# A change to a kernel

A Trainium2 kernel in raw Bass. Each change is traced through the code before it is run; then its result is given, and at the end why.

## The inputs

From the reference program:

~~~python
kernel_name = 'mk_cond_resid_d2_seqx_r4_254f24'
~~~

The reference program's inputs, by name, type and shape:

~~~text
x: float32 [32, 256, 256]
cond_1024: float32 [32, 256]
L0_cond_weight_matrix: float32 [512, 256]
L0_cond_W_proj: float32 [256, 256]
L0_cond_b_proj: float32 [256]
L1_cond_Wq1: float32 [256, 256]
L1_cond_bq1: float32 [256]
L1_cond_Wq2: float32 [256, 256]
L1_cond_bq2: float32 [256]
L1_cond_Wk1: float32 [256, 256]
L1_cond_bk1: float32 [256]
L1_cond_Wk2: float32 [256, 256]
L1_cond_bk2: float32 [256]
L1_cond_Wv: float32 [512, 256]
L1_cond_bv: float32 [256]
L1_cond_alpha: float32 []
~~~

## The kernel

This version passes the check below.

~~~python
from contextlib import ExitStack
import concourse.bass as bass
from concourse import mybir
ALU = mybir.AluOpType
ACT = mybir.ActivationFunctionType
AX = mybir.AxisListType
F32 = mybir.dt.float32
F32R = mybir.dt.float32r
P = 128
def build(nc, x_columns, we_rows, wu_rows, wp_rows, wq1_rows, wk1_rows, wq2_columns, wk2_columns, wv1_rows, wv2_rows,
          cond_columns, bias_columns, alpha, out):
    B, _, DT, S = x_columns.shape
    D = DT * P
    ST = S // P
    SCALE = float(D) ** -0.5
    assert DT == 2 and ST == 2 and B >= 8
    BROW = {n: i for i, n in enumerate(("bp", "bq1", "bk1", "bq2", "bk2", "bv"))}
    VN = D + 2
    NX, NO, NP, NV = 4, 3, 3, 3
    with ExitStack() as ctx:
        def sb(name, shape, dt=F32):
            return ctx.enter_context(nc.sbuf_tensor(name, shape, dt))
        def ps(name, shape):
            return ctx.enter_context(nc.psum_tensor(name, shape, F32))
        def sem(name):
            return ctx.enter_context(nc.semaphore(name))
        we_in = sb("we_in", [P, DT, D])
        wu_in = sb("wu_in", [P, DT, D])
        wp_in = sb("wp_in", [P, DT, D])
        wq1_in = sb("wq1_in", [P, DT, D])
        wk1_in = sb("wk1_in", [P, DT, D])
        wq2T_in = sb("wq2T_in", [P, DT, D])
        wk2T_in = sb("wk2T_in", [P, DT, D + 1])
        wv1_in = sb("wv1_in", [P, DT, D])
        wv2_in = sb("wv2_in", [P, DT, D])
        alpha_in = sb("alpha_in", [P, 1])
        condT = sb("condT", [P, DT, B])
        biasT = sb("biasT", [P, DT, len(BROW)])
        ident = sb("ident", [P, P])
        ones = sb("ones", [P, P])
        zeros = sb("zeros", [P, DT, S])
        warm = sb("warm", [P, 2])
        w_h = sb("w_h", [P, DT, D], F32R)
        w_l = sb("w_l", [P, DT, D], F32R)
        h_h = sb("h_h", [P, DT, D], F32R)
        h_l = sb("h_l", [P, DT, D], F32R)
        wv_h = sb("wv_h", [P, DT, VN], F32R)
        wv_l = sb("wv_l", [P, DT, VN], F32R)
        uT = sb("uT", [P, DT, B])
        rT = sb("rT", [P, DT, B])
        h0T = sb("h0T", [P, DT])
        q1T = sb("q1T", [P, DT, B])
        heads = sb("heads", [P, DT, B])
        bb = sb("bb", [P, DT, 1])
        cT = sb("cT", [P, DT, B])
        rowT = sb("rowT", [P, DT, B])
        c0_col = sb("c0_col", [P, 1])
        a1_neg = sb("a1_neg", [P, B])
        a1_diff = sb("a1_diff", [P, B])
        a1_exp = sb("a1_exp", [P, B])
        a1_sum = sb("a1_sum", [P, B])
        a1_rec = sb("a1_rec", [P, B])
        alpha_p1 = sb("alpha_p1", [P, B])
        neg_alpha_p1 = sb("neg_alpha_p1", [P, B])
        a_row_sum = sb("a_row_sum", [P, B])
        x_col = sb("x_col", [P, NX, DT, S])
        x_h = sb("x_h", [P, 2, DT, S], F32R)
        x_l = sb("x_l", [P, 2, DT, S], F32R)
        x1_h = sb("x1_h", [P, 2, DT, S], F32R)
        x1_l = sb("x1_l", [P, 2, DT, S], F32R)
        t_h = sb("t_h", [P, 2, DT, S], F32R)
        t_l = sb("t_l", [P, 2, DT, S], F32R)
        v_h = sb("v_h", [P, NV, ST, D], F32R)
        v_l = sb("v_l", [P, NV, ST, D], F32R)
        neg_max = sb("neg_max", [P, ST])
        neg_top = sb("neg_top", [P, ST])
        exp_bias = sb("exp_bias", [P, ST])
        e_nat = sb("e_nat", [P, ST, S])
        den = sb("den", [P, ST])
        r_den = sb("r_den", [P, ST])
        a_nat = sb("a_nat", [P, ST, S])
        a_h = sb("a_h", [P, 2, ST, S], F32R)
        a_l = sb("a_l", [P, 2, ST, S], F32R)
        o_sb = sb("o_sb", [P, NO, DT, S])
        o_ps = ps("o_ps", [P, NP, DT, S])
        t_ps = ps("t_ps", [P, DT, S])
        s_ps = ps("s_ps", [P, ST, S])
        at_ps = ps("at_ps", [P, ST, S])
        v_ps = ps("v_ps", [P, ST, 512])
        ld = {n: sem("ld_" + n) for n in ("we", "wu", "wp", "wq1", "wk1", "wq2", "wk2", "wv1", "wv2", "cond", "bias", "alpha")}
        x_loaded = [sem(f"x_loaded{n}") for n in range(NX)]
        o_stored = [sem(f"o_stored{n}") for n in range(NO)]
        ident_zero = sem("ident_zero")
        ident_made = sem("ident_made")
        ones_made = sem("ones_made")
        zeros_made = sem("zeros_made")
        pad_made = sem("pad_made")
        prep_pe = {n: sem("pe_" + n) for n in ("u", "r", "h", "h0", "heads", "sums")}
        prep_sb = {n: sem("sb_" + n) for n in ("w", "wh", "wl", "u", "r", "hh", "hl", "bb", "h0", "c0", "vh", "vl", "w2h", "w2l", "q1", "heads",
                                               "a1_neg", "sums", "a1_exp", "a1_sum", "a1_rec", "alpha_p1", "p1_columns", "a_row_sum",
                                               "c", "c_scaled", "rowT")}
        xh_done, xs_done = sem("xh_done"), sem("xs_done")
        x1_done, x1h_done, x1l_done = sem("x1_done"), sem("x1h_done"), sem("x1l_done")
        t_done, th_done, tl_done = sem("t_done"), sem("th_done"), sem("tl_done")
        v_done, vh_done, vl_done = sem("v_done"), sem("vh_done"), sem("vl_done")
        s_done, max_done, top_done, bias_done = sem("s_done"), sem("max_done"), sem("top_done"), sem("bias_done")
        e_done, rden_done, a_done = sem("e_done"), sem("rden_done"), sem("a_done")
        at_done, ah_done, al_done = sem("at_done"), sem("ah_done"), sem("al_done")
        av_done, o_done = sem("av_done"), sem("o_done")
        def pieces(bank):
            flat = bank.rearrange("p t n -> p (t n)")
            return [flat[:, n:n + DT * B].rearrange("p (t b) -> p t b", t=DT) for n in range(0, 512, DT * B)]
        u_ps = pieces(s_ps[:])[0]
        r_ps, q1_ps, k1_ps, c_ps = pieces(at_ps[:])[:4]
        sums_ps = at_ps[:].rearrange("p t n -> p (t n)")[:, 8 * B:9 * B]
        h0_ps = t_ps[:, :, 0:1]
        c0_ps = t_ps[:, 0, 1:2]
        def bias_of(name, t):
            return biasT[:, t, BROW[name]:BROW[name] + 1]
        block = ctx.enter_context(nc.Block())
        WARM_UP = 14
        @block.sync
        def _(sp):
            def load(j):
                if j >= NX:
                    sp.wait_ge(xs_done, j - NX + 1)
                sp.dma_start(x_col[:, j % NX], x_columns[j]).then_inc(x_loaded[j % NX], 16)
            load(0)
            sp.dma_start(we_in[:], we_rows).then_inc(ld["we"], 16)
            sp.dma_start(wk2T_in[:], wk2_columns).then_inc(ld["wk2"], 16)
            sp.dma_start(wq2T_in[:], wq2_columns).then_inc(ld["wq2"], 16)
            load(1)
            sp.dma_start(wv2_in[:], wv2_rows).then_inc(ld["wv2"], 16)
            sp.dma_start(wq1_in[:], wq1_rows).then_inc(ld["wq1"], 16)
            sp.dma_start(wk1_in[:], wk1_rows).then_inc(ld["wk1"], 16)
            load(2)
            sp.dma_start(wv1_in[:], wv1_rows).then_inc(ld["wv1"], 16)
            sp.dma_start(alpha_in[:], alpha.rearrange("(a n) -> a n", a=1).to_broadcast([P, 1])).then_inc(ld["alpha"], 16)
            load(3)
            for j in range(B):
                if j + NX < B:
                    load(j + NX)
                sp.wait_ge(o_done, j + 1)
                sp.dma_start(out[j], o_sb[:, j % NO]).then_inc(o_stored[j % NO], 16)
            for n in range(NO):
                sp.wait_ge(o_stored[n], 16 * len(range(n, B, NO)))
        @block.gpsimd
        def _(pool):
            nc.gpsimd.memset(ident[:], 0.0).then_inc(ident_zero, 1)
            pool.wait_ge(ident_zero, 1)
            nc.gpsimd.affine_select(out=ident[:], in_=ident[:], compare_op=ALU.not_equal, fill=1.0,
                                    base=0, pattern=[[-1, P]], channel_multiplier=1).then_inc(ident_made, 1)
            nc.gpsimd.memset(zeros[:], 0.0).then_inc(zeros_made, 1)
            nc.gpsimd.memset(ones[:], 1.0).then_inc(ones_made, 1)
            pool.wait_ge(zeros_made, 1)
            for j in range(B):
                pool.wait_ge(x_loaded[j % NX], 16 * (j // NX + 1))
                if j >= 2:
                    pool.wait_ge(x1_done, j - 1)
                nc.gpsimd.tensor_tensor(x_h[:, j % 2], x_col[:, j % NX], zeros[:], ALU.add).then_inc(xh_done, 1)
                pool.wait_ge(xh_done, j + 1)
                nc.gpsimd.tensor_tensor(x_l[:, j % 2], x_col[:, j % NX], x_h[:, j % 2].bitcast(F32), ALU.subtract).then_inc(xs_done, 1)
                if j == 0:
                    nc.gpsimd.memset(wv_h[:, :, D:VN].bitcast(F32), 0.0)
                    nc.gpsimd.memset(wv_l[:, :, D:VN].bitcast(F32), 0.0).then_inc(pad_made, 1)
        @block.tensor
        def _(pe):
            mm = nc.tensor.matmul
            def vector_product(dst, w, vT):
                for t in range(DT):
                    for c in range(DT):
                        last = mm(dst[:, t, :], w[:, c, t * P:(t + 1) * P], vT[:, c, :], start=(c == 0), stop=(c == DT - 1))
                return last
            def split_product(dst, terms, start=True):
                for n, (l, r) in enumerate(terms):
                    last = mm(dst, l, r, start=(start and n == 0), stop=(n == len(terms) - 1), skip_group_check=True)
                return last
            def rows_of_x1(i):
                n = i % 2
                for t in range(DT):
                    c0 = slice(t * P, (t + 1) * P)
                    last = split_product(o_ps[:, i % NP, t, :],
                                         [(w_h[:, c, c0], x_h[:, n, c, :]) for c in range(DT)]
                                         + [(w_l[:, c, c0], x_h[:, n, c, :]) for c in range(DT)]
                                         + [(w_h[:, c, c0], x_l[:, n, c, :]) for c in range(DT)], start=(t == 0))
                last.then_inc(x1_done, 1)
            def queries(i):
                n = i % 2
                for e in range(DT):
                    c0 = slice(e * P, (e + 1) * P)
                    last = split_product(t_ps[:, e, :],
                                         [(h_h[:, c, c0], x1_h[:, n, c, :]) for c in range(DT)]
                                         + [(h_l[:, c, c0], x1_h[:, n, c, :]) for c in range(DT)]
                                         + [(h_h[:, c, c0], x1_l[:, n, c, :]) for c in range(DT)])
                last.then_inc(t_done, 1)
            def values(i):
                n = i % 2
                for k in range(ST):
                    c0 = slice(k * P, (k + 1) * P)
                    last = split_product(v_ps[:, k, 0:VN],
                                         [(x1_h[:, n, c, c0], wv_h[:, c, :]) for c in range(DT)]
                                         + [(x1_h[:, n, c, c0], wv_l[:, c, :]) for c in range(DT)]
                                         + [(x1_l[:, n, c, c0], wv_h[:, c, :]) for c in range(DT)])
                last.then_inc(v_done, 1)
            def scores(i):
                n = i % 2
                pe.wait_ge(th_done, i + 1)
                for s in range(ST):
                    c0 = slice(s * P, (s + 1) * P)
                    split_product(s_ps[:, s, :],
                                  [(t_h[:, n, c, c0], x1_h[:, n, c, :]) for c in range(DT)]
                                  + [(t_h[:, n, c, c0], x1_l[:, n, c, :]) for c in range(DT)], start=(s == 0))
                pe.wait_ge(tl_done, i + 1)
                for s in range(ST):
                    c0 = slice(s * P, (s + 1) * P)
                    last = split_product(s_ps[:, s, :], [(t_l[:, n, c, c0], x1_h[:, n, c, :]) for c in range(DT)], start=False)
                last.then_inc(s_done, 1)
            def transposes(i):
                pe.wait_ge(al_done, i)
                pe.wait_ge(a_done, i + 1)
                for k in range(ST):
                    for s in range(ST):
                        last = nc.tensor.transpose(at_ps[:, k, s * P:(s + 1) * P], a_nat[:, s, k * P:(k + 1) * P], ident[:])
                last.then_inc(at_done, 1)
            def mix(i):
                n, m = i % 2, i % NV
                pe.wait_ge(vl_done, i + 1)
                pe.wait_ge(ah_done, i + 1)
                for t in range(DT):
                    c0 = slice(t * P, (t + 1) * P)
                    split_product(o_ps[:, i % NP, t, :],
                                  [(v_h[:, m, k, c0], a_h[:, n, k, :]) for k in range(ST)]
                                  + [(v_l[:, m, k, c0], a_h[:, n, k, :]) for k in range(ST)], start=False)
                pe.wait_ge(al_done, i + 1)
                for t in range(DT):
                    c0 = slice(t * P, (t + 1) * P)
                    last = split_product(o_ps[:, i % NP, t, :], [(v_h[:, m, k, c0], a_l[:, n, k, :]) for k in range(ST)], start=False)
                last.then_inc(av_done, 1)
            pe.wait_ge(ident_made, 1)
            for n in range(WARM_UP):
                nc.tensor.transpose(v_ps[:, 1, 0:P], ident[:], ident[:])
            pe.wait_ge(ld["cond"], 16)
            pe.wait_ge(ld["wp"], 16)
            vector_product(u_ps, wp_in, condT).then_inc(prep_pe["u"], 1)
            pe.wait_ge(prep_sb["u"], 1)
            pe.wait_ge(ld["wu"], 16)
            vector_product(r_ps, wu_in, uT).then_inc(prep_pe["r"], 1)
            pe.wait_ge(prep_sb["wh"], 1)
            pe.wait_ge(prep_sb["wl"], 1)
            pe.wait_ge(xs_done, 1)
            rows_of_x1(0)
            pe.wait_ge(ld["wq2"], 16)
            pe.wait_ge(ld["wk2"], 16)
            for t in range(DT):
                for c in range(DT):
                    last = mm(v_ps[:, t, 0:D + 1], wq2T_in[:, c, t * P:(t + 1) * P], wk2T_in[:, c, :], start=(c == 0), stop=(c == DT - 1))
                last.then_inc(prep_pe["h"], 1)
            pe.wait_ge(ld["bias"], 16)
            vector_product(h0_ps, wk2T_in, biasT[:, :, BROW["bq2"]:BROW["bq2"] + 1])
            pe.wait_ge(ones_made, 1)
            pe.wait_ge(prep_sb["bb"], 1)
            for c in range(DT):
                last = mm(c0_ps, ones[:], bb[:, c, :], start=(c == 0), stop=(c == DT - 1))
            last.then_inc(prep_pe["h0"], 1)
            pe.wait_ge(prep_sb["hh"], DT)
            pe.wait_ge(prep_sb["hl"], DT)
            pe.wait_ge(prep_sb["c0"], 1)
            pe.wait_ge(x1l_done, 1)
            queries(0)
            pe.wait_ge(xs_done, 2)
            rows_of_x1(1)
            pe.wait_ge(pad_made, 1)
            for n in ("vh", "vl", "w2h", "w2l"):
                pe.wait_ge(prep_sb[n], 1)
            values(0)
            scores(0)
            pe.wait_ge(prep_sb["r"], 1)
            pe.wait_ge(ld["wq1"], 16)
            vector_product(q1_ps, wq1_in, condT)
            pe.wait_ge(ld["wk1"], 16)
            vector_product(k1_ps, wk1_in, condT).then_inc(prep_pe["heads"], 1)
            pe.wait_ge(x1l_done, 2)
            queries(1)
            pe.wait_ge(prep_sb["heads"], 1)
            for c in range(DT):
                mm(sums_ps, ones[:], heads[:, c, :], start=(c == 0), stop=(c == DT - 1))
            pe.wait_ge(ld["wv1"], 16)
            vector_product(c_ps, wv1_in, condT).then_inc(prep_pe["sums"], 1)
            pe.wait_ge(xs_done, 3)
            rows_of_x1(2)
            pe.wait_ge(vl_done, 1)
            values(1)
            pe.wait_ge(prep_sb["c"], 1)
            transposes(0)
            for i in range(1, B - 2):
                scores(i)
                mix(i - 1)
                pe.wait_ge(x1l_done, i + 2)
                queries(i + 1)
                pe.wait_ge(xs_done, i + 3)
                pe.wait_ge(o_done, i)
                rows_of_x1(i + 2)
                pe.wait_ge(vl_done, i + 1)
                values(i + 1)
                transposes(i)
            scores(B - 2)
            pe.wait_ge(x1l_done, B)
            queries(B - 1)
            pe.wait_ge(vl_done, B - 1)
            values(B - 1)
            pe.wait_ge(e_done, B - 1)
            scores(B - 1)
            transposes(B - 2)
            mix(B - 3)
            mix(B - 2)
            transposes(B - 1)
            mix(B - 1)
        @block.scalar
        def _(act):
            copy, activation = nc.scalar.copy, nc.scalar.activation
            act.dma_start(wp_in[:], wp_rows).then_inc(ld["wp"], 16)
            act.dma_start(condT[:], cond_columns).then_inc(ld["cond"], 16)
            act.dma_start(biasT[:], bias_columns).then_inc(ld["bias"], 16)
            act.dma_start(wu_in[:], wu_rows).then_inc(ld["wu"], 16)
            act.wait_ge(ident_made, 1)
            activation(warm[:, 0:1], ident[:, 0:1], ACT.Gelu)
            act.wait_ge(prep_sb["w"], 1)
            copy(w_h[:], we_in[:]).then_inc(prep_sb["wh"], 1)
            act.wait_ge(prep_pe["u"], 1)
            act.wait_ge(ld["bias"], 16)
            for t in range(DT):
                last = activation(uT[:, t, :], u_ps[:, t, :], ACT.Gelu, bias=bias_of("bp", t))
            last.then_inc(prep_sb["u"], 1)
            activation(warm[:, 1:2], ident[:, 0:1], ACT.Exp)
            def x1_high(i):
                act.wait_ge(x1_done, i + 1)
                for t in range(DT):
                    last = activation(x1_h[:, i % 2, t, :], o_ps[:, i % NP, t, :], ACT.Identity, bias=rT[:, t, i:i + 1])
                last.then_inc(x1h_done, 1)
            def t_high(i):
                act.wait_ge(t_done, i + 1)
                for e in range(DT):
                    last = activation(t_h[:, i % 2, e, :], t_ps[:, e, :], ACT.Identity, bias=h0T[:, e:e + 1])
                last.then_inc(th_done, 1)
            def v_high(i):
                act.wait_ge(v_done, i + 1)
                copy(v_h[:, i % NV], v_ps[:, :, 0:D]).then_inc(vh_done, 1)
            def a_high(i):
                act.wait_ge(at_done, i + 1)
                copy(a_h[:, i % 2], at_ps[:]).then_inc(ah_done, 1)
            def exponent(i):
                act.wait_ge(bias_done, i + 1)
                for s in range(ST):
                    last = activation(e_nat[:, s, :], s_ps[:, s, :], ACT.Exp, bias=exp_bias[:, s:s + 1],
                                      accum_out=den[:, s:s + 1])
                last.then_inc(e_done, 1)
            def normalise(i):
                act.wait_ge(rden_done, i + 1)
                for s in range(ST):
                    last = activation(a_nat[:, s, :], e_nat[:, s, :], ACT.Identity, bias=neg_alpha_p1[:, i:i + 1],
                                      scale=r_den[:, s:s + 1])
                last.then_inc(a_done, 1)
            act.wait_ge(prep_sb["r"], 1)
            x1_high(0)
            for t in range(DT):
                act.wait_ge(prep_pe["h"], t + 1)
                activation(h_h[:, t, :], v_ps[:, t, 0:D], ACT.Copy, scale=SCALE).then_inc(prep_sb["hh"], 1)
            act.wait_ge(pad_made, 1)
            activation(wv_h[:, :, D:D + 1], v_ps[:, :, D:D + 1], ACT.Copy, scale=SCALE).then_inc(prep_sb["w2h"], 1)
            act.wait_ge(ld["wv2"], 16)
            copy(wv_h[:, :, 0:D], wv2_in[:]).then_inc(prep_sb["vh"], 1)
            act.wait_ge(prep_sb["h0"], 1)
            t_high(0)
            x1_high(1)
            v_high(0)
            exponent(0)
            t_high(1)
            act.wait_ge(prep_sb["sums"], 1)
            activation(a1_exp[:], a1_diff[:], ACT.Exp).then_inc(prep_sb["a1_exp"], 1)
            x1_high(2)
            act.wait_ge(prep_sb["p1_columns"], 1)
            normalise(0)
            for i in range(1, B - 1):
                a_high(i - 1)
                v_high(i)
                exponent(i)
                t_high(i + 1)
                normalise(i)
                if i + 2 < B:
                    x1_high(i + 2)
            v_high(B - 1)
            a_high(B - 2)
            exponent(B - 1)
            normalise(B - 1)
            a_high(B - 1)
        @block.vector
        def _(dve):
            tt, ts, stt = nc.vector.tensor_tensor, nc.vector.tensor_scalar, nc.vector.scalar_tensor_tensor
            def x1_low(i):
                dve.wait_ge(x1h_done, i + 1)
                for t in range(DT):
                    last = stt(out=x1_l[:, i % 2, t, :], in0=o_ps[:, i % NP, t, :], scalar=rT[:, t, i:i + 1],
                               in1=x1_h[:, i % 2, t, :].bitcast(F32), op0=ALU.add, op1=ALU.subtract)
                last.then_inc(x1l_done, 1)
            def t_low(i):
                dve.wait_ge(th_done, i + 1)
                for e in range(DT):
                    last = stt(out=t_l[:, i % 2, e, :], in0=t_ps[:, e, :], scalar=h0T[:, e:e + 1],
                               in1=t_h[:, i % 2, e, :].bitcast(F32), op0=ALU.add, op1=ALU.subtract)
                last.then_inc(tl_done, 1)
            def v_low(i):
                dve.wait_ge(vh_done, i + 1)
                tt(v_l[:, i % NV], v_ps[:, :, 0:D], v_h[:, i % NV].bitcast(F32), ALU.subtract).then_inc(vl_done, 1)
            def a_low(i):
                dve.wait_ge(ah_done, i + 1)
                tt(a_l[:, i % 2], at_ps[:], a_h[:, i % 2].bitcast(F32), ALU.subtract).then_inc(al_done, 1)
            def maximum(i):
                dve.wait_ge(s_done, i + 1)
                nc.vector.tensor_reduce(neg_max[:], s_ps[:], AX.X, ALU.max, negate=True).then_inc(max_done, 1)
            def exponent_bias(i):
                shift = v_ps[:, :, D:D + 1].rearrange("p s o -> p (s o)")
                dve.wait_ge(vh_done, i + 1)
                dve.wait_ge(max_done, i + 1)
                stt(out=neg_top[:], in0=neg_max[:], scalar=c0_col[:], in1=shift, op0=ALU.subtract, op1=ALU.subtract).then_inc(top_done, 1)
                dve.wait_ge(top_done, i + 1)
                stt(out=exp_bias[:], in0=neg_top[:], scalar=c0_col[:], in1=shift, op0=ALU.add, op1=ALU.add).then_inc(bias_done, 1)
            def denominator(i):
                dve.wait_ge(e_done, i + 1)
                nc.vector.reciprocal(r_den[:], den[:]).then_inc(rden_done, 1)
            def output(i):
                dve.wait_ge(av_done, i + 1)
                if i >= NO:
                    dve.wait_ge(o_stored[i % NO], 16 * (i // NO))
                tt(o_sb[:, i % NO], o_ps[:, i % NP], rowT[:, :, i:i + 1].to_broadcast([P, DT, S]), ALU.add).then_inc(o_done, 1)
            dve.wait_ge(ident_made, 1)
            dve.wait_ge(ld["we"], 16)
            for t in range(DT):
                block_t = we_in[:, t, t * P:(t + 1) * P]
                last = tt(block_t, block_t, ident[:], ALU.add)
            last.then_inc(prep_sb["w"], 1)
            dve.wait_ge(prep_sb["wh"], 1)
            tt(w_l[:], we_in[:], w_h[:].bitcast(F32), ALU.subtract).then_inc(prep_sb["wl"], 1)
            dve.wait_ge(ld["bias"], 16)
            tt(bb[:], biasT[:, :, BROW["bq2"]:BROW["bq2"] + 1], biasT[:, :, BROW["bk2"]:BROW["bk2"] + 1], ALU.mult).then_inc(prep_sb["bb"], 1)
            dve.wait_ge(prep_pe["r"], 1)
            nc.vector.tensor_copy(rT[:], r_ps).then_inc(prep_sb["r"], 1)
            x1_low(0)
            dve.wait_ge(prep_sb["hh"], DT)
            dve.wait_ge(prep_sb["w2h"], 1)
            for t in range(DT):
                stt(out=h_l[:, t, :], in0=v_ps[:, t, 0:D], scalar=SCALE, in1=h_h[:, t, :].bitcast(F32),
                    op0=ALU.mult, op1=ALU.subtract).then_inc(prep_sb["hl"], 1)
            stt(out=wv_l[:, :, D:D + 1], in0=v_ps[:, :, D:D + 1], scalar=SCALE, in1=wv_h[:, :, D:D + 1].bitcast(F32),
                op0=ALU.mult, op1=ALU.subtract).then_inc(prep_sb["w2l"], 1)
            dve.wait_ge(prep_pe["h0"], 1)
            ts(h0T[:].rearrange("p (t o) -> p t o", o=1), h0_ps, SCALE, None, ALU.mult).then_inc(prep_sb["h0"], 1)
            ts(c0_col[:], c0_ps, SCALE, None, ALU.mult).then_inc(prep_sb["c0"], 1)
            dve.wait_ge(prep_sb["vh"], 1)
            tt(wv_l[:, :, 0:D], wv2_in[:], wv_h[:, :, 0:D].bitcast(F32), ALU.subtract).then_inc(prep_sb["vl"], 1)
            t_low(0)
            x1_low(1)
            def heads_of_cond():
                dve.wait_ge(prep_pe["heads"], 1)
                for t in range(DT):
                    last = ts(q1T[:, t, :], q1_ps[:, t, :], bias_of("bq1", t), None, ALU.add)
                last.then_inc(prep_sb["q1"], 1)
                dve.wait_ge(prep_sb["q1"], 1)
                for t in range(DT):
                    last = stt(out=heads[:, t, :], in0=k1_ps[:, t, :], scalar=bias_of("bk1", t), in1=q1T[:, t, :],
                               op0=ALU.add, op1=ALU.mult)
                last.then_inc(prep_sb["heads"], 1)
            def uniform_softmax():
                dve.wait_ge(prep_pe["sums"], 1)
                ts(a1_neg[:], sums_ps, -SCALE, None, ALU.mult).then_inc(prep_sb["a1_neg"], 1)
                dve.wait_ge(prep_sb["a1_neg"], 1)
                stt(out=a1_diff[:], in0=sums_ps, scalar=SCALE, in1=a1_neg[:], op0=ALU.mult, op1=ALU.add)\
                    .then_inc(prep_sb["sums"], 1)
                for t in range(DT):
                    last = ts(cT[:, t, :], c_ps[:, t, :], bias_of("bv", t), None, ALU.add)
                last.then_inc(prep_sb["c"], 1)
            def p1_columns():
                dve.wait_ge(prep_sb["a1_exp"], 1)
                ts(a1_sum[:], a1_exp[:], float(S), None, ALU.mult).then_inc(prep_sb["a1_sum"], 1)
                dve.wait_ge(prep_sb["a1_sum"], 1)
                nc.vector.reciprocal(a1_rec[:], a1_sum[:]).then_inc(prep_sb["a1_rec"], 1)
                dve.wait_ge(prep_sb["a1_rec"], 1)
                dve.wait_ge(ld["alpha"], 16)
                stt(out=alpha_p1[:], in0=a1_exp[:], scalar=alpha_in[:], in1=a1_rec[:], op0=ALU.mult, op1=ALU.mult)\
                    .then_inc(prep_sb["alpha_p1"], 1)
                dve.wait_ge(prep_sb["alpha_p1"], 1)
                ts(neg_alpha_p1[:], alpha_p1[:], -1.0, None, ALU.mult).then_inc(prep_sb["p1_columns"], 1)
                ts(a_row_sum[:], alpha_p1[:], -float(S), 1.0, ALU.mult, ALU.add).then_inc(prep_sb["a_row_sum"], 1)
            def rows():
                dve.wait_ge(prep_sb["a_row_sum"], 1)
                dve.wait_ge(prep_sb["c"], 1)
                for t in range(DT):
                    last = tt(cT[:, t, :], cT[:, t, :], a_row_sum[:], ALU.mult)
                last.then_inc(prep_sb["c_scaled"], 1)
                dve.wait_ge(prep_sb["c_scaled"], 1)
                tt(rowT[:], cT[:], rT[:], ALU.add).then_inc(prep_sb["rowT"], 1)
            maximum(0)
            dve.wait_ge(prep_sb["c0"], 1)
            exponent_bias(0)
            v_low(0)
            heads_of_cond()
            denominator(0)
            uniform_softmax()
            t_low(1)
            p1_columns()
            x1_low(2)
            for i in range(1, B - 1):
                a_low(i - 1)
                maximum(i)
                exponent_bias(i)
                if i == 1:
                    rows()
                    dve.wait_ge(prep_sb["rowT"], 1)
                if i < B - 2:
                    output(i - 1)
                v_low(i)
                denominator(i)
                t_low(i + 1)
                if i + 2 < B:
                    x1_low(i + 2)
            v_low(B - 1)
            maximum(B - 1)
            exponent_bias(B - 1)
            a_low(B - 2)
            denominator(B - 1)
            output(B - 3)
            output(B - 2)
            a_low(B - 1)
            output(B - 1)
_BIASES = ["L0_cond_b_proj", "L1_cond_bq1", "L1_cond_bk1", "L1_cond_bq2", "L1_cond_bk2", "L1_cond_bv"]
def _rows(a):
    return a.reshape(a.shape[0] // P, P, a.shape[1]).transpose(1, 0, 2)
def _columns(a):
    return _rows(a.T)
def kernel(**inputs):
    import numpy as _np
    import concourse.bacc as _bacc
    from concourse import mybir as _mybir
    from concourse.bass_utils import run_bass_kernel_spmd as _run
    nc = _bacc.Bacc("TRN2", target_bir_lowering=False, num_devices=1)
    arrays, args = {}, []
    given = {name: _np.asarray(a) for name, a in inputs.items()}
    x = given["x"]
    b, s, d = x.shape
    wul, wv = given["L0_cond_weight_matrix"], given["L1_cond_Wv"]
    laid_out = {
        "x_columns": x.reshape(b, s, d // P, P).transpose(0, 3, 2, 1),
        "we_rows": _rows(wul[d:]),
        "wu_rows": _rows(wul[:d]),
        "wp_rows": _rows(given["L0_cond_W_proj"]),
        "wq1_rows": _rows(given["L1_cond_Wq1"]),
        "wk1_rows": _rows(given["L1_cond_Wk1"]),
        "wq2_columns": _columns(given["L1_cond_Wq2"]),
        "wk2_columns": _columns(_np.concatenate([given["L1_cond_Wk2"], given["L1_cond_bk2"][None, :]], axis=0)),
        "wv1_rows": _rows(wv[:d]),
        "wv2_rows": _rows(wv[d:]),
        "cond_columns": _columns(given["cond_1024"]),
        "bias_columns": _columns(_np.stack([given[name] for name in _BIASES])),
        "alpha": given["L1_cond_alpha"],
    }
    for name, a in laid_out.items():
        a = _np.ascontiguousarray(a)
        arrays[f"in_{name}"] = a
        args.append(nc.dram_tensor(f"in_{name}", a.shape, _mybir.dt.from_np(a.dtype), kind="ExternalInput").ap())
    out = nc.dram_tensor("out_0", (b, P, d // P, s), _mybir.dt.float32, kind="ExternalOutput").ap()
    build(nc, *args, out)
    r = _run(nc, [arrays], core_ids=[0])
    return r.results[0]["out_0"].transpose(0, 3, 2, 1).reshape(b, s, d)
~~~

## The check

Each version is built for the chip and then run in the instruction-level simulator with its race detector on. The run must end, and the outputs must be finite and agree with the reference within bounds. A version can fail by a data race, a semaphore race, a deadlock, NaN or inf, wrong values, a read of memory that it has not written, or a refusal by the build. The simulator fills memory that was never written with NaN and refuses most reads of bytes that still belong to an earlier tile.

## Change 1, to the kernel above

~~~diff
--- before.py
+++ after.py
@@ -50,8 +50,7 @@
         rT = sb("rT", [P, DT, B])
         h0T = sb("h0T", [P, DT])
         q1T = sb("q1T", [P, DT, B])
-        heads = sb("heads", [P, DT, B])
-        bb = sb("bb", [P, DT, 1])
+        heads = sb("heads", [P, DT, B + 1])
         cT = sb("cT", [P, DT, B])
         rowT = sb("rowT", [P, DT, B])
         c0_col = sb("c0_col", [P, 1])
@@ -96,7 +95,7 @@
         zeros_made = sem("zeros_made")
         pad_made = sem("pad_made")
         prep_pe = {n: sem("pe_" + n) for n in ("u", "r", "h", "h0", "heads", "sums")}
-        prep_sb = {n: sem("sb_" + n) for n in ("w", "wh", "wl", "u", "r", "hh", "hl", "bb", "h0", "c0", "vh", "vl", "w2h", "w2l", "q1", "heads",
+        prep_sb = {n: sem("sb_" + n) for n in ("w", "wh", "wl", "u", "r", "hh", "hl", "h0", "c0", "vh", "vl", "w2h", "w2l", "q1", "heads",
                                                "a1_neg", "sums", "a1_exp", "a1_sum", "a1_rec", "alpha_p1", "p1_columns", "a_row_sum",
                                                "c", "c_scaled", "rowT")}
         xh_done, xs_done = sem("xh_done"), sem("xs_done")
@@ -106,25 +105,28 @@
         s_done, max_done, top_done, bias_done = sem("s_done"), sem("max_done"), sem("top_done"), sem("bias_done")
         e_done, rden_done, a_done = sem("e_done"), sem("rden_done"), sem("a_done")
         at_done, ah_done, al_done = sem("at_done"), sem("ah_done"), sem("al_done")
+        a2_done, ah2_done = sem("a2_done"), sem("ah2_done")
         av_done, o_done = sem("av_done"), sem("o_done")
         def pieces(bank):
             flat = bank.rearrange("p t n -> p (t n)")
             return [flat[:, n:n + DT * B].rearrange("p (t b) -> p t b", t=DT) for n in range(0, 512, DT * B)]
         u_ps = pieces(s_ps[:])[0]
         r_ps, q1_ps, k1_ps, c_ps = pieces(at_ps[:])[:4]
-        sums_ps = at_ps[:].rearrange("p t n -> p (t n)")[:, 8 * B:9 * B]
-        h0_ps = t_ps[:, :, 0:1]
-        c0_ps = t_ps[:, 0, 1:2]
+        sums_ps = at_ps[:].rearrange("p t n -> p (t n)")[:, 8 * B:9 * B + 1]
+        h0_ps = pieces(s_ps[:])[1][:, :, 0:1]
+        last_ps = (at_ps[:, 0, :], t_ps[:, 0, :])
         def bias_of(name, t):
             return biasT[:, t, BROW[name]:BROW[name] + 1]
         block = ctx.enter_context(nc.Block())
-        WARM_UP = 14
+        WARM_UP = 7
         @block.sync
         def _(sp):
             def load(j):
                 if j >= NX:
                     sp.wait_ge(xs_done, j - NX + 1)
                 sp.dma_start(x_col[:, j % NX], x_columns[j]).then_inc(x_loaded[j % NX], 16)
+            sp.dma_start(wp_in[:], wp_rows).then_inc(ld["wp"], 16)
+            sp.dma_start(wu_in[:], wu_rows).then_inc(ld["wu"], 16)
             load(0)
             sp.dma_start(we_in[:], we_rows).then_inc(ld["we"], 16)
             sp.dma_start(wk2T_in[:], wk2_columns).then_inc(ld["wk2"], 16)
@@ -133,17 +135,21 @@
             sp.dma_start(wv2_in[:], wv2_rows).then_inc(ld["wv2"], 16)
             sp.dma_start(wq1_in[:], wq1_rows).then_inc(ld["wq1"], 16)
             sp.dma_start(wk1_in[:], wk1_rows).then_inc(ld["wk1"], 16)
+            sp.dma_start(wv1_in[:], wv1_rows).then_inc(ld["wv1"], 16)
             load(2)
-            sp.dma_start(wv1_in[:], wv1_rows).then_inc(ld["wv1"], 16)
             sp.dma_start(alpha_in[:], alpha.rearrange("(a n) -> a n", a=1).to_broadcast([P, 1])).then_inc(ld["alpha"], 16)
             load(3)
-            for j in range(B):
+            for j in range(B - 1):
                 if j + NX < B:
                     load(j + NX)
                 sp.wait_ge(o_done, j + 1)
                 sp.dma_start(out[j], o_sb[:, j % NO]).then_inc(o_stored[j % NO], 16)
+            for t in range(DT):
+                sp.wait_ge(o_done, B + t)
+                sp.dma_start(out[B - 1][:, t, :], o_sb[:, (B - 1) % NO, t, :]).then_inc(o_stored[(B - 1) % NO], 16)
             for n in range(NO):
-                sp.wait_ge(o_stored[n], 16 * len(range(n, B, NO)))
+                last = DT - 1 if n == (B - 1) % NO else 0
+                sp.wait_ge(o_stored[n], 16 * (len(range(n, B, NO)) + last))
         @block.gpsimd
         def _(pool):
             nc.gpsimd.memset(ident[:], 0.0).then_inc(ident_zero, 1)
@@ -179,19 +185,27 @@
                 n = i % 2
                 for t in range(DT):
                     c0 = slice(t * P, (t + 1) * P)
-                    last = split_product(o_ps[:, i % NP, t, :],
-                                         [(w_h[:, c, c0], x_h[:, n, c, :]) for c in range(DT)]
-                                         + [(w_l[:, c, c0], x_h[:, n, c, :]) for c in range(DT)]
-                                         + [(w_h[:, c, c0], x_l[:, n, c, :]) for c in range(DT)], start=(t == 0))
+                    split_product(o_ps[:, i % NP, t, :],
+                                  [(w_h[:, c, c0], x_h[:, n, c, :]) for c in range(DT)]
+                                  + [(w_h[:, c, c0], x_l[:, n, c, :]) for c in range(DT)], start=(t == 0))
+                if i == 0:
+                    pe.wait_ge(prep_sb["wl"], 1)
+                for t in range(DT):
+                    c0 = slice(t * P, (t + 1) * P)
+                    last = split_product(o_ps[:, i % NP, t, :], [(w_l[:, c, c0], x_h[:, n, c, :]) for c in range(DT)], start=False)
                 last.then_inc(x1_done, 1)
             def queries(i):
                 n = i % 2
                 for e in range(DT):
                     c0 = slice(e * P, (e + 1) * P)
-                    last = split_product(t_ps[:, e, :],
-                                         [(h_h[:, c, c0], x1_h[:, n, c, :]) for c in range(DT)]
-                                         + [(h_l[:, c, c0], x1_h[:, n, c, :]) for c in range(DT)]
-                                         + [(h_h[:, c, c0], x1_l[:, n, c, :]) for c in range(DT)])
+                    split_product(t_ps[:, e, :],
+                                  [(h_h[:, c, c0], x1_h[:, n, c, :]) for c in range(DT)]
+                                  + [(h_h[:, c, c0], x1_l[:, n, c, :]) for c in range(DT)], start=(e == 0))
+                if i == 0:
+                    pe.wait_ge(prep_sb["hl"], DT)
+                for e in range(DT):
+                    c0 = slice(e * P, (e + 1) * P)
+                    last = split_product(t_ps[:, e, :], [(h_l[:, c, c0], x1_h[:, n, c, :]) for c in range(DT)], start=False)
                 last.then_inc(t_done, 1)
             def values(i):
                 n = i % 2
@@ -222,10 +236,21 @@
                     for s in range(ST):
                         last = nc.tensor.transpose(at_ps[:, k, s * P:(s + 1) * P], a_nat[:, s, k * P:(k + 1) * P], ident[:])
                 last.then_inc(at_done, 1)
+            def last_transposes(i):
+                for s in range(ST):
+                    pe.wait_ge((a_done, a2_done)[s], (i + 1, 1)[s])
+                    for k in range(ST):
+                        last = nc.tensor.transpose(last_ps[k][:, s * P:(s + 1) * P], a_nat[:, s, k * P:(k + 1) * P], ident[:])
+                last.then_inc(at_done, 1)
+            def keep_warm(n):
+                for _ in range(n):
+                    nc.tensor.transpose(v_ps[:, 1, 0:P], ident[:], ident[:])
             def mix(i):
                 n, m = i % 2, i % NV
                 pe.wait_ge(vl_done, i + 1)
                 pe.wait_ge(ah_done, i + 1)
+                if i == B - 1:
+                    pe.wait_ge(ah2_done, 1)
                 for t in range(DT):
                     c0 = slice(t * P, (t + 1) * P)
                     split_product(o_ps[:, i % NP, t, :],
@@ -237,16 +262,16 @@
                     last = split_product(o_ps[:, i % NP, t, :], [(v_h[:, m, k, c0], a_l[:, n, k, :]) for k in range(ST)], start=False)
                 last.then_inc(av_done, 1)
             pe.wait_ge(ident_made, 1)
-            for n in range(WARM_UP):
-                nc.tensor.transpose(v_ps[:, 1, 0:P], ident[:], ident[:])
+            keep_warm(WARM_UP)
             pe.wait_ge(ld["cond"], 16)
             pe.wait_ge(ld["wp"], 16)
             vector_product(u_ps, wp_in, condT).then_inc(prep_pe["u"], 1)
+            keep_warm(3)
             pe.wait_ge(prep_sb["u"], 1)
             pe.wait_ge(ld["wu"], 16)
             vector_product(r_ps, wu_in, uT).then_inc(prep_pe["r"], 1)
+            keep_warm(5)
             pe.wait_ge(prep_sb["wh"], 1)
-            pe.wait_ge(prep_sb["wl"], 1)
             pe.wait_ge(xs_done, 1)
             rows_of_x1(0)
             pe.wait_ge(ld["wq2"], 16)
@@ -256,41 +281,36 @@
                     last = mm(v_ps[:, t, 0:D + 1], wq2T_in[:, c, t * P:(t + 1) * P], wk2T_in[:, c, :], start=(c == 0), stop=(c == DT - 1))
                 last.then_inc(prep_pe["h"], 1)
             pe.wait_ge(ld["bias"], 16)
-            vector_product(h0_ps, wk2T_in, biasT[:, :, BROW["bq2"]:BROW["bq2"] + 1])
-            pe.wait_ge(ones_made, 1)
-            pe.wait_ge(prep_sb["bb"], 1)
-            for c in range(DT):
-                last = mm(c0_ps, ones[:], bb[:, c, :], start=(c == 0), stop=(c == DT - 1))
-            last.then_inc(prep_pe["h0"], 1)
+            vector_product(h0_ps, wk2T_in, biasT[:, :, BROW["bq2"]:BROW["bq2"] + 1]).then_inc(prep_pe["h0"], 1)
             pe.wait_ge(prep_sb["hh"], DT)
-            pe.wait_ge(prep_sb["hl"], DT)
-            pe.wait_ge(prep_sb["c0"], 1)
             pe.wait_ge(x1l_done, 1)
             queries(0)
             pe.wait_ge(xs_done, 2)
             rows_of_x1(1)
+            pe.wait_ge(prep_sb["r"], 1)
+            pe.wait_ge(ld["wq1"], 16)
+            vector_product(q1_ps, wq1_in, condT)
+            pe.wait_ge(ld["wk1"], 16)
+            vector_product(k1_ps, wk1_in, condT)
+            pe.wait_ge(ld["wv1"], 16)
+            vector_product(c_ps, wv1_in, condT).then_inc(prep_pe["heads"], 1)
             pe.wait_ge(pad_made, 1)
             for n in ("vh", "vl", "w2h", "w2l"):
                 pe.wait_ge(prep_sb[n], 1)
             values(0)
+            pe.wait_ge(ones_made, 1)
+            pe.wait_ge(prep_sb["heads"], 1)
+            pe.wait_ge(prep_sb["c"], 1)
+            for c in range(DT):
+                last = mm(sums_ps, ones[:], heads[:, c, :], start=(c == 0), stop=(c == DT - 1))
+            last.then_inc(prep_pe["sums"], 1)
             scores(0)
-            pe.wait_ge(prep_sb["r"], 1)
-            pe.wait_ge(ld["wq1"], 16)
-            vector_product(q1_ps, wq1_in, condT)
-            pe.wait_ge(ld["wk1"], 16)
-            vector_product(k1_ps, wk1_in, condT).then_inc(prep_pe["heads"], 1)
             pe.wait_ge(x1l_done, 2)
             queries(1)
-            pe.wait_ge(prep_sb["heads"], 1)
-            for c in range(DT):
-                mm(sums_ps, ones[:], heads[:, c, :], start=(c == 0), stop=(c == DT - 1))
-            pe.wait_ge(ld["wv1"], 16)
-            vector_product(c_ps, wv1_in, condT).then_inc(prep_pe["sums"], 1)
             pe.wait_ge(xs_done, 3)
             rows_of_x1(2)
             pe.wait_ge(vl_done, 1)
             values(1)
-            pe.wait_ge(prep_sb["c"], 1)
             transposes(0)
             for i in range(1, B - 2):
                 scores(i)
@@ -307,31 +327,30 @@
             pe.wait_ge(x1l_done, B)
             queries(B - 1)
             pe.wait_ge(vl_done, B - 1)
+            pe.wait_ge(bias_done, B - 1)
             values(B - 1)
             pe.wait_ge(e_done, B - 1)
             scores(B - 1)
             transposes(B - 2)
             mix(B - 3)
             mix(B - 2)
-            transposes(B - 1)
+            last_transposes(B - 1)
             mix(B - 1)
         @block.scalar
         def _(act):
             copy, activation = nc.scalar.copy, nc.scalar.activation
-            act.dma_start(wp_in[:], wp_rows).then_inc(ld["wp"], 16)
             act.dma_start(condT[:], cond_columns).then_inc(ld["cond"], 16)
             act.dma_start(biasT[:], bias_columns).then_inc(ld["bias"], 16)
-            act.dma_start(wu_in[:], wu_rows).then_inc(ld["wu"], 16)
             act.wait_ge(ident_made, 1)
             activation(warm[:, 0:1], ident[:, 0:1], ACT.Gelu)
-            act.wait_ge(prep_sb["w"], 1)
-            copy(w_h[:], we_in[:]).then_inc(prep_sb["wh"], 1)
             act.wait_ge(prep_pe["u"], 1)
             act.wait_ge(ld["bias"], 16)
             for t in range(DT):
                 last = activation(uT[:, t, :], u_ps[:, t, :], ACT.Gelu, bias=bias_of("bp", t))
             last.then_inc(prep_sb["u"], 1)
             activation(warm[:, 1:2], ident[:, 0:1], ACT.Exp)
+            act.wait_ge(prep_sb["w"], 1)
+            copy(w_h[:], we_in[:]).then_inc(prep_sb["wh"], 1)
             def x1_high(i):
                 act.wait_ge(x1_done, i + 1)
                 for t in range(DT):
@@ -373,13 +392,13 @@
             t_high(0)
             x1_high(1)
             v_high(0)
+            act.wait_ge(prep_sb["sums"], 1)
+            activation(a1_exp[:], a1_diff[:], ACT.Exp).then_inc(prep_sb["a1_exp"], 1)
             exponent(0)
             t_high(1)
-            act.wait_ge(prep_sb["sums"], 1)
-            activation(a1_exp[:], a1_diff[:], ACT.Exp).then_inc(prep_sb["a1_exp"], 1)
-            x1_high(2)
             act.wait_ge(prep_sb["p1_columns"], 1)
             normalise(0)
+            x1_high(2)
             for i in range(1, B - 1):
                 a_high(i - 1)
                 v_high(i)
@@ -391,8 +410,11 @@
             v_high(B - 1)
             a_high(B - 2)
             exponent(B - 1)
-            normalise(B - 1)
-            a_high(B - 1)
+            act.wait_ge(rden_done, B)
+            activation(a_nat[:, 0, :], e_nat[:, 0, :], ACT.Identity, bias=neg_alpha_p1[:, B - 1:B],
+                       scale=r_den[:, 0:1]).then_inc(a_done, 1)
+            act.wait_ge(at_done, B)
+            copy(a_h[:, (B - 1) % 2, 0, :], last_ps[0]).then_inc(ah_done, 1)
         @block.vector
         def _(dve):
             tt, ts, stt = nc.vector.tensor_tensor, nc.vector.tensor_scalar, nc.vector.scalar_tensor_tensor
@@ -441,7 +463,7 @@
             dve.wait_ge(prep_sb["wh"], 1)
             tt(w_l[:], we_in[:], w_h[:].bitcast(F32), ALU.subtract).then_inc(prep_sb["wl"], 1)
             dve.wait_ge(ld["bias"], 16)
-            tt(bb[:], biasT[:, :, BROW["bq2"]:BROW["bq2"] + 1], biasT[:, :, BROW["bk2"]:BROW["bk2"] + 1], ALU.mult).then_inc(prep_sb["bb"], 1)
+            tt(heads[:, :, B:B + 1], biasT[:, :, BROW["bq2"]:BROW["bq2"] + 1], biasT[:, :, BROW["bk2"]:BROW["bk2"] + 1], ALU.mult)
             dve.wait_ge(prep_pe["r"], 1)
             nc.vector.tensor_copy(rT[:], r_ps).then_inc(prep_sb["r"], 1)
             x1_low(0)
@@ -454,7 +476,6 @@
                 op0=ALU.mult, op1=ALU.subtract).then_inc(prep_sb["w2l"], 1)
             dve.wait_ge(prep_pe["h0"], 1)
             ts(h0T[:].rearrange("p (t o) -> p t o", o=1), h0_ps, SCALE, None, ALU.mult).then_inc(prep_sb["h0"], 1)
-            ts(c0_col[:], c0_ps, SCALE, None, ALU.mult).then_inc(prep_sb["c0"], 1)
             dve.wait_ge(prep_sb["vh"], 1)
             tt(wv_l[:, :, 0:D], wv2_in[:], wv_h[:, :, 0:D].bitcast(F32), ALU.subtract).then_inc(prep_sb["vl"], 1)
             t_low(0)
@@ -466,18 +487,19 @@
                 last.then_inc(prep_sb["q1"], 1)
                 dve.wait_ge(prep_sb["q1"], 1)
                 for t in range(DT):
-                    last = stt(out=heads[:, t, :], in0=k1_ps[:, t, :], scalar=bias_of("bk1", t), in1=q1T[:, t, :],
+                    last = stt(out=heads[:, t, 0:B], in0=k1_ps[:, t, :], scalar=bias_of("bk1", t), in1=q1T[:, t, :],
                                op0=ALU.add, op1=ALU.mult)
                 last.then_inc(prep_sb["heads"], 1)
+                for t in range(DT):
+                    last = ts(cT[:, t, :], c_ps[:, t, :], bias_of("bv", t), None, ALU.add)
+                last.then_inc(prep_sb["c"], 1)
             def uniform_softmax():
                 dve.wait_ge(prep_pe["sums"], 1)
-                ts(a1_neg[:], sums_ps, -SCALE, None, ALU.mult).then_inc(prep_sb["a1_neg"], 1)
+                ts(c0_col[:], sums_ps[:, B:B + 1], SCALE, None, ALU.mult).then_inc(prep_sb["c0"], 1)
+                ts(a1_neg[:], sums_ps[:, 0:B], -SCALE, None, ALU.mult).then_inc(prep_sb["a1_neg"], 1)
                 dve.wait_ge(prep_sb["a1_neg"], 1)
-                stt(out=a1_diff[:], in0=sums_ps, scalar=SCALE, in1=a1_neg[:], op0=ALU.mult, op1=ALU.add)\
+                stt(out=a1_diff[:], in0=sums_ps[:, 0:B], scalar=SCALE, in1=a1_neg[:], op0=ALU.mult, op1=ALU.add)\
                     .then_inc(prep_sb["sums"], 1)
-                for t in range(DT):
-                    last = ts(cT[:, t, :], c_ps[:, t, :], bias_of("bv", t), None, ALU.add)
-                last.then_inc(prep_sb["c"], 1)
             def p1_columns():
                 dve.wait_ge(prep_sb["a1_exp"], 1)
                 ts(a1_sum[:], a1_exp[:], float(S), None, ALU.mult).then_inc(prep_sb["a1_sum"], 1)
@@ -498,18 +520,20 @@
                 last.then_inc(prep_sb["c_scaled"], 1)
                 dve.wait_ge(prep_sb["c_scaled"], 1)
                 tt(rowT[:], cT[:], rT[:], ALU.add).then_inc(prep_sb["rowT"], 1)
+            heads_of_cond()
+            uniform_softmax()
             maximum(0)
             dve.wait_ge(prep_sb["c0"], 1)
             exponent_bias(0)
+            p1_columns()
             v_low(0)
-            heads_of_cond()
             denominator(0)
-            uniform_softmax()
             t_low(1)
-            p1_columns()
             x1_low(2)
             for i in range(1, B - 1):
                 a_low(i - 1)
+                if i == B - 2:
+                    v_low(i)
                 maximum(i)
                 exponent_bias(i)
                 if i == 1:
@@ -517,7 +541,7 @@
                     dve.wait_ge(prep_sb["rowT"], 1)
                 if i < B - 2:
                     output(i - 1)
-                v_low(i)
+                    v_low(i)
                 denominator(i)
                 t_low(i + 1)
                 if i + 2 < B:
@@ -527,10 +551,21 @@
             exponent_bias(B - 1)
             a_low(B - 2)
             denominator(B - 1)
+            dve.wait_ge(rden_done, B)
+            ts(a_nat[:, 1, :], e_nat[:, 1, :], r_den[:, 1:2], neg_alpha_p1[:, B - 1:B], ALU.mult, ALU.add).then_inc(a2_done, 1)
             output(B - 3)
             output(B - 2)
-            a_low(B - 1)
-            output(B - 1)
+            dve.wait_ge(at_done, B)
+            nc.vector.tensor_copy(a_h[:, (B - 1) % 2, 1, :], last_ps[1]).then_inc(ah2_done, 1)
+            dve.wait_ge(ah2_done, 1)
+            dve.wait_ge(ah_done, B)
+            for k in range(ST):
+                last = tt(a_l[:, (B - 1) % 2, k, :], last_ps[k], a_h[:, (B - 1) % 2, k, :].bitcast(F32), ALU.subtract)
+            last.then_inc(al_done, 1)
+            dve.wait_ge(av_done, B)
+            dve.wait_ge(o_stored[(B - 1) % NO], 16 * ((B - 1) // NO))
+            for t in range(DT):
+                ts(o_sb[:, (B - 1) % NO, t, :], o_ps[:, (B - 1) % NP, t, :], rowT[:, t, B - 1:B], None, ALU.add).then_inc(o_done, 1)
 _BIASES = ["L0_cond_b_proj", "L1_cond_bq1", "L1_cond_bk1", "L1_cond_bq2", "L1_cond_bk2", "L1_cond_bv"]
 def _rows(a):
     return a.reshape(a.shape[0] // P, P, a.shape[1]).transpose(1, 0, 2)
~~~

### Trace

**Step 1. The hunks in order.**
- `heads` grows to `[P, DT, B + 1]`. `bb` and its semaphore go.
- `a2_done` and `ah2_done` are new. `sums_ps` takes B+1 columns, `h0_ps` moves from `t_ps` to `s_ps`, `c0_ps` goes, `last_ps` names halves of `at_ps` and `t_ps`, and `WARM_UP` is 7.
- SP takes the `wp` and `wu` loads, `wv1` moves, and the last output is stored in two halves.
- `rows_of_x1` and `queries` issue their low-weight terms last, with the waits on `wl` and `hl` inside. `queries` uses `start=(e == 0)`.
- `last_transposes` and `keep_warm` are new, and `mix` gains a wait.
- PE prologue: q1, k1 and c come before `values(0)`, sums before `scores(0)`. Tail: a `bias_done` wait and `last_transposes`.
- ACT: `w_h` copy after uT, `a1_exp` before `exponent(0)`, `x1_high(2)` after `normalise(0)`, and half of the last normalise and copy.
- DVE: bias product into `heads`, cT in `heads_of_cond`, prologue reordered, `v_low(B-2)` earlier, and a split tail.

**Step 2. PSUM layout.** `o_ps` has 3 banks, `v_ps` 2, and `t_ps`, `s_ps`, `at_ps` one each: 8. Are the scratch columns disjoint? With B=8, r, q1, k1, c take 0..63 of `at_ps` and sums 64..72. In `s_ps`, u has 0..15 and h0 has columns 16 and 24. They are disjoint.

**Step 3. Accumulation bits.** Does `queries` lose a partial sum now that its groups interleave? For e=0 the first matmul has start and clears the bits of the whole bank. For e=1 nothing has start, so its first matmul overwrites and the second adds. The later `h_l` terms use `start=False` and find bits set on both halves. That is the `first_mm` rule of the Trainium skill's PSUM page. With the old per-e start, this split would have been destroyed. `rows_of_x1` has start only at t=0, its `w_l` terms add, and `mix` adds later.

**Step 4. h0 in `s_ps`.** The PE writes h0 after `wait_ge(prep_sb["u"], 1)`, so ACT has read u. Can `scores(0)` overwrite h0 before DVE reads it? ACT waits `prep_sb["h0"]` before `t_high(0)`, and `scores(0)` waits `th_done` 1. The chain is complete.

**Step 5. The `heads` column.** The `tt` into `heads[:, :, B:B+1]` has no increment. DVE is strict FIFO, and a later DVE instruction increments `prep_sb["heads"]`, on which the PE waits before sums. Columns 0:B come from the stt pair, so all B+1 are written. Column B sums bq2*bk2 over partitions and both c, the old c0 value.

**Step 6. `at_ps` in the prologue.** q1 is written after `prep_sb["r"]`. k1 and c follow, each overwriting its own columns. Sums waits `heads` and `c`, hence DVE has finished reading q1, k1 and c. Does `transposes(0)` overtake the c0 read, whose semaphore the PE no longer waits on? It needs `a_done` 1, so `rden_done` 1, `e_done` 1 and `bias_done` 1, issued after DVE's `wait_ge(prep_sb["c0"], 1)`. The a1 reads precede `sums`, `a1_exp` and `p1_columns`, which `normalise(0)` awaits.

**Step 7. Does the prologue deadlock?**
- PE: `queries(0)`, `rows_of_x1(1)`, heads, `values(0)`, sums, `scores(0)`.
- DVE: `h_l`, h0T, vl, `t_low(0)`, `x1_low(1)`, heads, softmax, `maximum(0)`, bias, p1, `v_low(0)`, denominator, `t_low(1)`, `x1_low(2)`.
- ACT: `t_high(0)`, `x1_high(1)`, `v_high(0)`, a1_exp, `exponent(0)`, `t_high(1)`, `normalise(0)`, `x1_high(2)`.

`t_low(0)` needs `queries(0)`, which needs `hl` 2, given earlier. PE sums needs heads and c, given before DVE awaits sums. a1_exp needs only sums. DVE's p1 needs a1_exp, which ACT performs before needing bias. `t_high(1)` needs `queries(1)`, which needs `x1l_done` 2, already given. `x1_high(2)` needs `rows_of_x1(2)`, which needs `xs_done` 3. Pool's third trip needs `x1_done` 1. No cycle appears.

**Step 8. Early warm transposes.** They write `v_ps` bank 1 before the h product on the same engine, and no reader exists yet. The h product then starts afresh. `w_h` needs `w`, and `w_l` needs `wh`. The PE's `wait_ge(prep_sb["wl"], 1)` sits before the first `w_l` read.

**Step 9. Middle trip, B=8, i=3.** DVE runs a_low(2), maximum(3), bias(3), output(2), v_low(3). `rows_of_x1(5)` takes slot 2 after `o_done` 3, which is output(2). `values(4)` waits `vl_done` 4, and the shift read precedes v_low(3). Unchanged order.

**Step 10. i=6=B-2.** `v_low(6)` now precedes the shift read of `exponent_bias(6)`. Can `values(7)` overwrite the shift column? The PE waits `vl_done` 7 and then `bias_done` 7, and the second bias stt is the last shift reader. Does that new wait cycle? It needs `s_done` 7 from `scores(6)`, issued earlier. It does not.

**Step 11. The split normalise.** DVE writes `a_nat[:, 1]`. Is `transposes(6)` still reading it? DVE ran `a_low(6)`, which waited `ah_done` 7; ACT had waited `at_done` 7. Ordered. `e_nat` is ready by `e_done` 8, and DVE waits `rden_done` 8 before its scalar read, as the Vector page's warning on same-engine read-after-write requires. Both pointer scalars are fp32, and e*r + neg_alpha equals ACT's formula. ACT writes the other half and raises `a_done` to 8.

**Step 12. `last_transposes(7)`.** `at_ps` readers are covered by `mix(6)`'s waits on `ah_done` 7 and `al_done` 7. `t_ps` readers are covered by `scores(7)`'s `th_done` 8 and `tl_done` 8. Each s waits its own half. `last_ps[k]` gets columns s*P from `a_nat[:, s, kP..]`, the old mapping. `at_done` becomes 8.

**Step 13. Last copies.** ACT reads the `at_ps` bank and DVE the `t_ps` bank, so no bank is shared. DVE touches `at_ps` only after `ah_done` 8. The `a_h` and `a_l` slot 1 was last read by `mix(5)`, before `at_done` 8 on the PE. `al_done` was 7 and becomes 8 once. `mix(7)` waits `ah_done` 8, `ah2_done` 1 and `al_done` 8, so both halves are present.

**Step 14. Last store.** `o_done` is 7 after output(6), then 8 and 9, matching `B + t`. Slot 1 receives stores 1, 4 and two halves of 7. DVE waits 32, and neither half can be issued before that. The final wait is 16*(2... corrected: `range(1, 8, 3)` is 1, 4, 7, so 16*(3+1)=64, exactly the total. No intermediate wait sees both halves in flight. The halves are disjoint in DRAM and SBUF.

**Step 15. Weighing.** No fault was found. The riskiest new access is the PE write of `t_ps` and `at_ps` in `last_transposes`, closed by `pe.wait_ge(tl_done, i + 1)` in `scores(B - 1)` and `pe.wait_ge(al_done, i + 1)` in `mix(B - 2)`. Next is `v_low(B-2)` ahead of the shift read, closed by `pe.wait_ge(bias_done, B - 1)`. The forecast is a pass.

Verdict before the run: it passes the check (chance of passing: 90 in 100).

### Result

The version passed the check. It also gave the right result on a Trainium2 chip.

## Why change 1 passed

A near version failed with a data race:

~~~text
PsumBankConflict: PSUM bank conflict (core 0): DVE READ(v_ps) and the earlier PE WRITE(v_ps) both use PSUM bank 6, partitions 0-31, and nothing orders them: the earlier instruction is PE instruction #2031 and engine DVE is only synchronized with PE instructions through #2013.
Prior Instruction I-2750 :  PE Matmult out=[dt.float32@v_ps_set:[[1024, 128], [1, 258]]] in=[dt.float32r@wv_h_set+258:[[516, 128], [1, 258]], dt.float32r@x1_l_set+768:[[1024, 128], [1, 128]]] start_tensor_calc=False stop_tensor_calc=True tile_size=(128, 128) tile_position=(0, 0) 
[cut]
~~~

From that version to this one:

~~~diff
--- before.py
+++ after.py
@@ -328,4 +328,5 @@
             queries(B - 1)
             pe.wait_ge(vl_done, B - 1)
+            pe.wait_ge(bias_done, B - 1)
             values(B - 1)
             pe.wait_ge(e_done, B - 1)
~~~

The easiest place to break was the earlier `v_low(i)` at `i == B - 2`. DVE reads the shift column of `v_ps` in `exponent_bias(i)`, and in that one trip `v_low` now comes first. `values(B - 1)` rewrites `v_ps` and used to wait only on `vl_done` at `B - 1`. In the kernel before the change that count came from a `v_low` issued after both bias instructions, so it covered the shift reads too. With `v_low` moved ahead, `vl_done` says nothing about them.

The added `pe.wait_ge(bias_done, B - 1)` restores the order: the second `stt` of `exponent_bias(B - 2)` is the last shift reader, and DVE runs in order.

The near version lacks only that line. Its message pairs a DVE read of `v_ps` with an earlier PE write of 258 columns from `x1_l` and `wv_h`, which is a matmul of `values`. DVE was synchronised with the PE only through #2013, before write #2031. The read is likely the shift read of `exponent_bias(B - 2)`; the message as cut does not name that instruction. The rule that two engines on one bank and quadrant must be ordered comes from the message and from the Trainium skill's PSUM page.

The trace in hindsight. The forecast was right. Step 10 decided it: it names `values(B - 1)`, with B=8 `values(7)`, against the shift column and closes it with the `bias_done` wait, which is what the near version's message confirms. Step 2 counts 8 banks; `o_ps` 3, `v_ps` 2 and three single ones recount to 8. Step 14 corrected itself midway, and 16*(3+1)=64 holds for slot 1 with B=8. Step 14 also says "neither half can be issued before that", which holds through `o_done`. Step 13's "`a_h` and `a_l` slot 1 was last read by `mix(5)`" holds with B=8. The pass settles the doubts about a prologue cycle (step 7) and the moved h0 (step 4) in the simulator; the chip's right result was reported separately.

To carry over. When a read or copy that raises a release semaphore is moved ahead of another reader of the same PSUM bank, check whether the writer's wait on that semaphore also stood for the other reader, and look for a separate wait on that reader's own completion.
